# A change to a kernel

A Trainium2 kernel in raw Bass. Each change is traced through the code before it is run; then its result is given, and at the end why.

## The inputs

The reference program's inputs, by name, type and shape:

~~~text
x: float32 [12500, 128]
src: int32 [200000]
dst: int32 [200000]
edge_weight1: float32 [200000, 1]
L0_gnn_W1: float32 [256, 256]
L0_gnn_b1: float32 [256]
L0_gnn_W2: float32 [512, 128]
L0_gnn_b2: float32 [128]
L1_gnn_W_in: float32 [128, 128]
L1_gnn_b_in: float32 [128]
L1_gnn_Wq: float32 [2, 128, 128]
L1_gnn_bq: float32 [2, 128]
L1_gnn_Wk: float32 [2, 128, 128]
L1_gnn_bk: float32 [2, 128]
L1_gnn_Wv: float32 [2, 128, 128]
L1_gnn_bv: float32 [2, 128]
L1_gnn_We: float32 [2, 1, 128]
L1_gnn_Wskip: float32 [2, 128, 128]
L1_gnn_bskip: float32 [2, 128]
L1_gnn_Wbeta: float32 [2, 384, 1]
L1_gnn_bn_gamma: float32 [2, 128]
L1_gnn_bn_beta: float32 [2, 128]
~~~

## The kernel

This version passes the check below. Parts that the changes do not touch are left out, as marked.

~~~python
from contextlib import ExitStack, contextmanager
import concourse.bass as bass
from concourse import mybir
ALU = mybir.AluOpType
ACT = mybir.ActivationFunctionType
AX_X = mybir.AxisListType.X
F32 = mybir.dt.float32
I32 = mybir.dt.int32
P = 128
N = 12500
E = 200000
D = 128
HID = 256
HEADS = 4
C = D // HEADS
# ... lines 16 to 18 left out
NB = -(-N // P)
NP = NB * P
CH = 16
GR = 4
KG = CH // GR
STEPS = -(-(-(-E // P) + NB - 1) // (P)) * P
STEPS = STEPS if STEPS % (2 * CH) == 0 else STEPS + CH
NC_ = STEPS // CH
PAIRS = NC_ // 2
SJ = STEPS // P
GB = 7
NG = NB // GB
GN = GB * P
QW = D + HEADS
AW = HEADS * (C + 2)
MW = D + 1
RING = 2 * CH
PW = 3 * P + 4
RK = 3
HK = 5
assert NB % GB == 0 and NC_ % 2 == 0 and SJ * P == STEPS
class Chain:
    def __init__(self, eng, sem):
        self.eng, self.sem, self.base, self.n = eng, sem, 0, 0
    def link(self, ins):
        self.n += 1
        ins.then_inc(self.sem, 1)
        self.eng.wait_ge(self.sem, self.base + self.n)
    def mark(self, ins):
        self.n += 1
        ins.then_inc(self.sem, 1)
        return self.n
    def need(self, mark):
        self.eng.wait_ge(self.sem, self.base + mark)
# ... lines 53 to 61 left out
def room(nc, phase):
    with ExitStack() as ctx:
        def sb(name, shape, dt=F32):
            return ctx.enter_context(nc.sbuf_tensor(f"{phase}_{name}", shape, dt))
        def psum(name, shape):
            return ctx.enter_context(nc.psum_tensor(f"{phase}_{name}", shape, F32))
# ... lines 68 to 71 left out
        yield sb, psum, sem
# ... lines 73 to 78 left out
def declare(nc, t, ctx):
    def dram(name, shape, dt=F32):
        return nc.dram_tensor(name, shape, dt, kind="Internal").ap()
    def sb(name, shape, dt=F32):
        return ctx.enter_context(nc.sbuf_tensor(name, shape, dt))
# ... lines 84 to 88 left out
    t.step_d = dram("step_records", [STEPS, HK])
# ... lines 90 to 104 left out
def declare_sums(nc, t, ctx):
    t.acc = ctx.enter_context(nc.sbuf_tensor("sums", [P, NB * AW], F32))
    t.qreg = ctx.enter_context(nc.sbuf_tensor("query_table", [P, NB * QW], F32))
def setup_phase(nc, t, src, dst, wgt):
    with room(nc, "setup") as (sb, psum, sem):
# ... lines 110 to 139 left out
        both = sb("both", [P, SJ])
        srec = sb("srec", [P, SJ, HK])
        erec = sb("erec", [P, NC_, RK * CH])
        srec_i = sb("srec_i", [P, NC_, CH], I32)
        ps = psum("ps_turn", [P, 4, 512])
# ... lines 145 to 162 left out
        with nc.Block() as block:
# ... lines 164 to 196 left out
            def _(pool):
# ... lines 198 to 202 left out
                def gather(out, table, index, j):
                    pool.indirect_dma_start(out[:, j, :], None, table,
                                            bass.IndirectOffsetOnAxis(ap=index[:, j:j + 1], axis=0)).then_inc(rows_in, 16)
# ... lines 206 to 265 left out
            def _(pe):
                pe.wait_ge(recs_ready, 1)
                for j in range(SJ):
                    if j >= 4:
                        pe.wait_ge(copied, j - 3)
                    for k, rows_f in enumerate((rel, wrow, dead, sf)):
                        last = pe.transpose(ps[:, j % 4, P * k:P * k + P], rows_f[:, j, :], t.ident[:, :])
                    last.then_inc(turned, 1)
            @block.scalar
            def _(act):
                per = P // CH
                for j in range(SJ):
                    act.wait_ge(turned, j + 1)
                    act.activation(
                        erec[:, per * j:per * j + per, :].rearrange("p c (k t) -> p k c t", k=RK),
                        ps[:, j % 4, 0:RK * P].rearrange("p (k c t) -> p k c t", k=RK, c=per), ACT.Copy)
                    act.activation(srec_i[:, per * j:per * j + per, :],
                                   ps[:, j % 4, RK * P:4 * P].rearrange("p (c t) -> p c t", c=per),
# ... lines 284 to 286 left out
def rows_of_turn(table, g):
    return block_rows(table)[:, bass.ds(g * GB, GB), :]
def sums_of_turn(t, g, width):
    return t.acc[:, bass.ds(g * (GB * width), GB * width)].rearrange("p (j w) -> p j w", w=width)
def staggered(eng, front, back, chain=None, per=0):
# ... lines 292 to 299 left out
    last = NG // 2 - 1
    front(turn(last, 1))
    back(turn(last, 0))
    back(turn(last, 1))
# ... lines 304 to 307 left out
class Norm:
# ... lines 309 to 315 left out
    def moments(self, dve, chain, x, h):
        for j in range(GB):
            last = dve.bn_stats(self.stats[:, j, :], x[:, j, :])
        chain.link(last)
        dve.sem_inc(self.go_aggr, 1)
        for j in range(GB):
            last = dve.bn_aggr(self.mv[:, h, j, :], self.stats[:, j, :])
        chain.link(last)
# ... lines 324 to 332 left out
    def apply(self, act, n, h, y, x):
        act.wait_ge(self.ln_ready, n + 1)
        for j in range(GB):
            last = act.activation(y[:, j, :], x[:, j, :], ACT.Relu, bias=self.shift[:, h, j:j + 1],
                                  scale=self.rstd[:, h, j:j + 1])
        return last
def x_of_turn(t, n):
    return t.qreg[:, bass.ds(n * GN, GN)].rearrange("p (j d) -> p j d", d=D)
def norm_phase(nc, t, x):
    with room(nc, "norm") as (sb, psum, sem):
# ... lines 343 to 384 left out
def sage_edges(nc, t, table, tag):
    with room(nc, tag) as (sb, psum, sem):
        msg = sb("msg", [P, RING, MW])
        sel = sb("sel", [P, RING, P])
# ... lines 389 to 391 left out
        ps = psum("ps_sums", [P, 4, 512])
# ... lines 393 to 396 left out
        gathered = [sem(f"gathered{k}") for k in range(2 * KG)]
        rec_used, ps_used = sem("rec_used"), sem("ps_used")
        sel_ready, sums_ready, chain_v = sem("sel_ready"), sem("sums_ready"), sem("chain_v")
        with nc.Block() as block:
            @block.sync
            def _(sp):
                with sp.Fori(0, PAIRS) as g:
                    for h in range(2):
                        c = g * 2 + h
                        sp.wait_ge(sums_ready, KG * c + KG)
                        sp.dma_start(src[:, h, :], t.src_d[:, bass.ds(c, 1), :]).then_inc(src_in[h], 16)
                        sp.wait_ge(rec_used, c + 1)
                        sp.dma_start(rec[:, h, :], t.edge_d[:, bass.ds(c, 1), :]).then_inc(rec_in[h], 16)
                        sp.dma_start(blk[:, h, :], t.b_d[bass.ds(c, 1), :]).then_inc(blk_in[h], 16)
            @block.gpsimd
            def _(pool):
                pool.wait_ge(zeroed, 2)
                with pool.Fori(0, PAIRS) as g:
                    for h in range(2):
                        c = g * 2 + h
                        pool.wait_ge(src_in[h], 16 * g + 16)
                        for k in range(KG):
                            pool.wait_ge(sums_ready, KG * c + k + 1)
                            pool.sem_inc(go_p, 1)
                            for i in range(GR):
                                slot = h * CH + k * GR + i
                                pool.indirect_dma_start(
                                    msg[:, slot, 0:D], None, table,
                                    bass.IndirectOffsetOnAxis(ap=src[:, h, k * GR + i:k * GR + i + 1], axis=0)).then_inc(gathered[h * KG + k], 16)
            @block.vector
            def _(dve):
                chain = Chain(dve, chain_v)
                dve.memset(t.acc[:, :], 0.0).then_inc(zeroed, 1)
                dve.memset(msg[:, :, D:MW], 1.0).then_inc(zeroed, 1)
                dve.wait_ge(zeroed, 2)
                dve.sem_inc(rec_used, 2)
                dve.sem_inc(ps_used, 2)
                regs = [dve.alloc_register(f"{tag}_block{i}") for i in range(CH)]
                with chain.turns(PAIRS, 2 * CH) as g:
                    for h in range(2):
                        c = g * 2 + h
                        dve.wait_ge(rec_in[h], 16 * g + 16)
                        for k in range(KG):
                            place = rec[:, h, k * GR:k * GR + GR]
                            dve.tensor_tensor(sel[:, h * CH + k * GR:h * CH + k * GR + GR, :],
                                              bc(t.iota[:, :], 1, [P, GR, P]), bc(place, 2, [P, GR, P]),
                                              ALU.is_equal).then_inc(sel_ready, 1)
# ... lines 444 to 446 left out
                        at = [dve.snap(r, min_val=0, max_val=NB - 1) for r in regs]
                        for k in range(KG):
                            dve.wait_ge(sums_ready, KG * c + k + 1 + 2 * KG)
                            for i in range(GR):
                                a = t.acc[:, bass.ds(at[k * GR + i] * MW, MW)]
                                part = ps[:, 2 * (k % 2) + i // 2, (i % 2) * MW:(i % 2) * MW + MW]
                                chain.link(dve.tensor_tensor(a, a, part, ALU.add))
                            dve.sem_inc(ps_used, 1)
                        dve.sem_inc(rec_used, 1)
            @block.tensor
            def _(pe):
                pe.sem_inc(sums_ready, 2 * KG)
                with pe.Fori(0, PAIRS) as g:
                    for h in range(2):
                        for k in range(KG):
                            n = g * (2 * KG) + (h * KG + k + 1)
                            pe.wait_ge(sel_ready, n)
                            pe.wait_ge(gathered[h * KG + k], 16 * GR * g + 16 * GR)
                            pe.wait_ge(ps_used, n)
                            for i in range(GR):
                                slot = h * CH + k * GR + i
                                last = pe.matmul(ps[:, 2 * (k % 2) + i // 2, (i % 2) * MW:(i % 2) * MW + MW],
                                                 sel[:, slot, :], msg[:, slot, :], start=True, stop=True)
                            last.then_inc(sums_ready, 1)
SPLIT = ((0, 512), (512, GN))
def sage_dense(nc, t, w1, b1, w2, b2):
    with room(nc, "sage_dense") as (sb, psum, sem):
# ... lines 474 to 484 left out
        ps = psum("ps_in", [P, 4 * 512])
        psh = psum("ps_hid", [P, 2, 1024])
# ... lines 487 to 490 left out
        with nc.Block() as block:
# ... lines 492 to 503 left out
            def _(dve):
                chain = Chain(dve, chain_v)
                dve.wait_ge(w_in, 80)
                def average(n):
                    a = sums_of_turn(t, n, MW)
                    iv = t.inv[:, bass.ds(n * GB, GB)]
# ... lines 510 to 515 left out
                def take_own(n):
                    dve.wait_ge(nbr_ready, n + 2)
                    dve.wait_ge(stored, 32 * n + 32)
                    dve.tensor_tensor(own[:, :, :], ps[:, 0:GB * 2 * D].rearrange("p (j w) -> p j w", j=GB)[:, :, 0:D],
# ... lines 520 to 527 left out
            def _(pe):
                def turn_rows(n):
# ... lines 530 to 533 left out
                    for j in range(GB):
                        last = pe.transpose(psh[:, 1, P * j:P * j + P], mean[:, j, :], t.ident[:, :])
                    last.then_inc(turned, 1)
                def hidden(n):
                    pe.wait_ge(copied, n * 2 + 2)
                    for c in range(2):
                        for lo, hi in SPLIT:
                            for s, rows in ((0, hT), (1, aT)):
                                last = pe.matmul(psh[:, c, lo:hi], w1s[:, s, P * c:P * c + P], rows[:, lo:hi],
                                                 start=(s == 0), stop=(s == 1))
                        last.then_inc(hid_ready, 1)
                    pe.wait_ge(hid_copied, n * 2 + 2)
                def project(n):
                    pe.wait_ge(own_ready, n + 1)
                    for j in range(GB):
                        for c in range(2):
                            last = pe.matmul(ps[:, 2 * D * j:2 * D * j + 2 * D], hid[:, c, P * j:P * j + P],
                                             w2s[:, c, :, :].rearrange("k s o -> k (s o)"), start=(c == 0), stop=(c == 1))
                    last.then_inc(out_ready, 1)
# ... lines 553 to 562 left out
            def _(act):
# ... lines 564 to 571 left out
                def take_nbr(n):
                    act.wait_ge(out_ready, n + 1)
                    act.wait_ge(stored, 32 * n + 32)
                    act.activation(nbr[:, :, :], ps[:, 0:GB * 2 * D].rearrange("p (j w) -> p j w", j=GB)[:, :, D:2 * D],
# ... lines 576 to 591 left out
def sage_output(nc, t, w_in_, b_in_):
    with room(nc, "sage_output") as (sb, psum, sem):
# ... lines 594 to 607 left out
        ps = psum("ps_turn", [P, 1024])
        psw = psum("ps_win", [P, 1024])
# ... lines 610 to 617 left out
        with nc.Block() as block:
# ... lines 619 to 630 left out
            def _(dve):
# ... lines 632 to 634 left out
                def front(turn):
                    n, h, g = turn
                    link(dve.tensor_tensor(y[:, h, :, :], sums_of_turn(t, n, MW)[:, :, 0:D],
                                           bc(t.inv[:, bass.ds(n * GB, GB)], 2, full), ALU.mult))
# ... lines 639 to 657 left out
            def _(pe):
                pe.sem_inc(turned, 1)
                pe.wait_ge(w_in, 32)
                def body(turn):
# ... lines 662 to 664 left out
                    for j in range(GB):
                        last = pe.transpose(ps[:, P * j:P * j + P], hn[:, j, :], t.ident[:, :])
                    last.then_inc(turned, 1)
                    pe.wait_ge(copied, n + 2)
                    pe.wait_ge(res_ready, n + 1)
                    for lo, hi in SPLIT:
                        last = pe.matmul(psw[:, lo:hi], ws[:, :], hT[:, lo:hi], start=True, stop=True)
                    last.then_inc(prod_ready, 1)
                in_order(pe, body)
            @block.scalar
            def _(act):
# ... lines 676 to 685 left out
                def back(turn):
# ... lines 687 to 695 left out
                    act.activation(hT[:, :], ps[:, 0:GN], ACT.Copy).then_inc(copied, 1)
# ... lines 697 to 700 left out
                    act.dma_start(t.hT_d[:, bass.ds(n * GN, GN)], res[:, :]).then_inc(stored, 16)
# ... lines 702 to 707 left out
def conv_project(nc, t, layer, a):
    with room(nc, f"project{layer}") as (sb, psum, sem):
# ... lines 710 to 715 left out
        ps = psum("ps_proj", [P, GB, 512])
# ... lines 717 to 720 left out
        with nc.Block() as block:
            @block.sync
            def _(sp):
# ... lines 724 to 727 left out
                with sp.Fori(0, NG // 2) as g:
                    for h in range(2):
                        n = g * 2 + h
                        sp.wait_ge(proj_ready, n * 2 + 2)
                        sp.dma_start(hT[:, h, :], t.hT_d[:, bass.ds(n * GN, GN)]).then_inc(h_in[h], 16)
            @block.tensor
            def _(pe):
                pe.wait_ge(w_in, 16 * 7)
                pe.sem_inc(proj_ready, 4)
                with pe.Fori(0, NG // 2) as g:
                    for h in range(2):
                        n = g * 2 + h
                        pe.wait_ge(h_in[h], 16 * g + 16)
                        for s, (lo, hi) in enumerate(PARTS):
                            pe.wait_ge(kv_ready, n * 2 + s + 1)
                            for j in range(lo, hi):
                                last = pe.matmul(ps[:, j, 0:3 * D], hT[:, h, P * j:P * j + P],
                                                 ws[:, :, :].rearrange("k s o -> k (s o)"), start=True, stop=True)
                            last.then_inc(proj_ready, 1)
            @block.vector
            def _(dve):
# ... lines 749 to 752 left out
                with chain.turns(NG // 2, 8) as g:
                    for h in range(2):
                        n = g * 2 + h
                        rows = t.qreg[:, bass.ds(n * (GB * QW), GB * QW)].rearrange("p (j w) -> p j w", w=QW)
                        for s, (lo, hi) in enumerate(PARTS):
                            part = [P, hi - lo, D]
                            dve.wait_ge(proj_ready, n * 2 + s + 5)
                            m = chain.mark(dve.scalar_tensor_tensor(rows[:, lo:hi, 0:D], ps[:, lo:hi, 0:D], SCALE,
# ... lines 761 to 763 left out
                            dve.tensor_tensor(kv[:, h, lo:hi, :], ps[:, lo:hi, D:3 * D],
                                              bc(bs[:, 1:3, :].rearrange("p k d -> p (k d)"), 1, [P, hi - lo, 2 * D]),
                                              ALU.add).then_inc(kv_ready, 1)
                            chain.need(m)
# ... lines 768 to 770 left out
                                              AX_X, ALU.add).then_inc(q_ready, 1)
            @block.scalar
            def _(act):
                for h in range(2):
                    act.sem_inc(stored[h], 16)
                with act.Fori(0, NG // 2) as g:
                    for h in range(2):
                        n = g * 2 + h
                        act.wait_ge(kv_ready, n * 2 + 4)
                        act.dma_start(rows_of_turn(t.kv_d, n), kv[:, h, :, :]).then_inc(stored[h], 16)
                for h in range(2):
# ... lines 782 to 787 stand in the diff
        kv = sb("kv", [P, RING, 2 * D])
        sel = sb("sel", [P, RING, P])
        selT = sb("selT", [P, KG, GR * P])
        src = sb("src", [P, 2, CH], I32)
        rec = sb("rec", [P, 2, RK * CH])
        blk = sb("blk", [1, 2, CH], I32)
        pen = sb("pen", [HR, 2, PW])
        stp = sb("stp", [HEADS, 2, CH, HK])
        prod = sb("prod", [P, 2, GR, D])
        score = sb("score", [P, HEADS, CH])
        qwe = sb("qwe", [P, HEADS, CH])
# ... lines 799 to 806 left out
        sides = sb("sides", [HEADS, 2, CH])
        picked = sb("picked", [HR, 2, CH])
        side = sb("side", [HR, 2])
        newtop = sb("newtop", [HEADS, 1])
        drop = sb("drop", [HEADS, 1])
        fac = sb("fac", [HEADS, 1])
        facm = sb("facm", [HEADS, HEADS])
        node = sb("node", [HEADS, P])
        rescale = sb("rescale", [P, HEADS])
        pv = sb("pv", [P, CH, HEADS, C + 2])
        away = sb("away", [P, 2, GR, P])
# ... lines 818 to 824 stand in the diff
        psSides = psM[0:HR, 160:160 + 2 * CH]
        psFac = psM[:, 192:192 + HEADS]
        psExp = psM[:, 196:196 + HR]
        rec_in, blk_in, src_in, place_in = (
            [sem(f"{k}{h}") for h in range(2)] for k in ("rec_in", "blk_in", "src_in", "place_in"))
        gathered = [sem(f"gathered{k}") for k in range(2 * KG)]
        ready, go_v, go_p, go_t, chain_v = (sem(k) for k in ("ready", "go_v", "go_p", "go_t", "chain_v"))
        scored, rec_used, blk_used, away_ready = (sem(k) for k in ("scored", "rec_used", "blk_used", "away_ready"))
        sel_ready, selT_ready, awayT_ready, place_used, q_ready, q_used = (
            sem(k) for k in ("sel_ready", "selT_ready", "awayT_ready", "place_used", "q_ready", "q_used"))
        rows_ready, ends_ready, ends_summed, sides_ready, sides_spread, drop_ready, fac_exp, fac_ready, fac_spread = (
            sem(k) for k in ("rows_ready", "ends_ready", "ends_summed", "sides_ready", "sides_spread", "drop_ready",
# ... lines 837 to 842 stand in the diff
            with loop as g:
                stages(chunk(g, 1), chunk(g, 0))
                stages(chunk(g + 1, 0), chunk(g, 1))
            stages(chunk(PAIRS - 1, 1), chunk(PAIRS - 1, 0))
            stages(None, chunk(PAIRS - 1, 1))
        with nc.Block() as block:
            @block.sync
            def _(sp):
                with sp.Fori(0, PAIRS) as g:
                    for h in range(2):
                        c = g * 2 + h
                        sp.wait_ge(scored, c + 1)
                        sp.dma_start(src[:, h, :], t.src_d[:, bass.ds(c, 1), :]).then_inc(src_in[h], 16)
                        sp.wait_ge(rec_used, c + 1)
                        sp.dma_start(rec[:, h, :], t.edge_d[:, bass.ds(c, 1), :]).then_inc(rec_in[h], 16)
                        for k in range(HEADS):
                            sp.dma_start(pen[CH * k:CH * k + CH, h, :], t.pen_d[bass.ds(c * CH, CH), :]).then_inc(rec_in[h], 16)
                        sp.dma_start(stp[:, h, :, :], t.step_d[bass.ds(c * CH, CH), :].partition_broadcast(HEADS)).then_inc(rec_in[h], 16)
                        sp.wait_ge(place_used, c + 1)
                        sp.dma_start(place[:, h, :], t.place_d[bass.ds(c, 1), :].rearrange("a n -> (a n)")
                                     .partition_broadcast(P)).then_inc(place_in[h], 16)
                        sp.wait_ge(blk_used, c + 1)
                        sp.dma_start(blk[:, h, :], t.b_d[bass.ds(c, 1), :]).then_inc(blk_in[h], 16)
            @block.gpsimd
            def _(pool):
                with pool.Fori(0, PAIRS) as g:
                    for h in range(2):
                        c = g * 2 + h
                        pool.wait_ge(src_in[h], 16 * g + 16)
                        for k in range(KG):
                            pool.wait_ge(pv_ready, KG * c + k + 1)
                            pool.sem_inc(go_p, 1)
                            for i in range(GR):
                                j = k * GR + i
                                pool.indirect_dma_start(
                                    kv[:, h * CH + j, :], None, t.kv_d,
                                    bass.IndirectOffsetOnAxis(ap=src[:, h, j:j + 1], axis=0)).then_inc(gathered[h * KG + k], 16)
            @block.vector
            def _(dve):
                chain = Chain(dve, chain_v)
                link, mark, need = chain.link, chain.mark, chain.need
                regs = [dve.alloc_register(f"{tag}_sumblock{i}") for i in range(CH)]
# ... lines 885 to 891 stand in the diff
                def multiply(a, k):
                    c, h, g = a
                    lo = h * CH + k * GR
                    if k == 0:
                        dve.wait_ge(rec_in[h], 96 * g + 96)
                    dve.wait_ge(q_ready, KG * c + k + 1 + KG)
                    dve.wait_ge(gathered[h * KG + k], 16 * GR * g + 16 * GR)
                    return mark(dve.tensor_tensor(
                        prod[:, k % 2, :, :].rearrange("p (b s) d -> p b s d", s=2), query(a, k)[:, :, :, 0:D],
                        kv[:, lo:lo + GR, 0:D].rearrange("p (b s) d -> p b s d", s=2), ALU.mult))
                def score_sum(a, k, multiplied):
                    need(multiplied)
                    return mark(dve.tensor_reduce(score[:, :, k * GR:k * GR + GR].rearrange("p h i -> p i h"),
                                                  prod[:, k % 2, :, :].rearrange("p i (h c) -> p i h c", h=HEADS),
                                                  AX_X, ALU.add))
                def edge_term(a, k):
                    c, h, g = a
                    w = rec[:, h, CH + k * GR:CH + k * GR + GR].rearrange("p (b s) -> p b s", s=2)
                    dve.tensor_tensor(qwe[:, :, k * GR:k * GR + GR].rearrange("p h (b s) -> p b s h", s=2),
                                      query(a, k)[:, :, :, D:QW], bc(w, 3, [P, 2, 2, HEADS]), ALU.mult).then_inc(q_used, 1)
                def weigh(b, k):
                    c, h, g = b
                    lo, j = h * CH + k * GR, k * GR
                    dve.tensor_tensor(pv[:, j:j + GR, :, 0:C],
                                      kv[:, lo:lo + GR, D:2 * D].rearrange("p i (h c) -> p i h c", h=HEADS),
                                      pv[:, j:j + GR, :, C:C + 1].to_broadcast([P, GR, HEADS, C]),
                                      ALU.mult).then_inc(pv_ready, 1)
# ... lines 919 to 1002 stand in the diff
                    m2 = mark(dve.tensor_tensor_scan(fromright[:, CH - 1::-1], step[3][:, ::-1],
                                                     psEnds[:, 2 * CH - 1:CH - 1:-1], -BIG, ALU.add, ALU.max))
                    need(m1)
                    m1 = mark(dve.tensor_tensor(sides[:, 0, :], fromleft[:, 0:CH], step[0], ALU.add))
                    need(m2)
                    dve.tensor_tensor(sides[:, 1, :], fromright[:, 1:CH + 1], step[2], ALU.add).then_inc(sides_ready, 1)
                    need(m1)
# ... lines 1010 to 1025 stand in the diff
                    m = mark(dve.scalar_tensor_tensor(top[:, :], pen[:, h, P + 1:2 * P + 1], side[:, 0:1], run[:, :],
                                                      ALU.add, ALU.max))
                    need(m)
                    m = mark(dve.scalar_tensor_tensor(top[:, :], pen[:, h, 2 * P + 1:3 * P + 1], side[:, 1:2], top[:, :],
# ... lines 1030 to 1043 stand in the diff
                    dve.tensor_tensor(pv[:, :, :, C + 1], p, bc(rec[:, h, CH:2 * CH], 2, [P, CH, HEADS]), ALU.mult)
                    dve.wait_ge(fac_spread, c + 1)
# ... lines 1046 to 1056 stand in the diff
                    pe.wait_ge(blk_in[h], 16 * g + 16)
                    pe.sem_inc(go_t, 1)
                    pe.load(regs, blk[0:1, h, :])
                    return loaded()
                def loaded():
                    return [pe.snap(r, min_val=0, max_val=NB - 1) for r in regs]
                def queries(a, k, at):
                    c, h, g = a
                    pe.wait_ge(selT_ready, KG * c + k + 1)
                    pe.wait_ge(q_used, KG * c + k + 1)
                    for i in range(GR):
                        last = pe.matmul(psQ[:, 2 * (k % 2) + i // 2, (i % 2) * QW:(i % 2) * QW + QW],
# ... lines 1069 to 1101 stand in the diff
                              start=True, stop=True).then_inc(sides_spread, 1)
                    if following is not None:
                        at = blocks_of(following)
                        queries(following, 0, at)
                    pe.wait_ge(fac_ready, c + 1)
                    pe.sem_inc(go_t, 1)
                    pe.matmul(psFac, node[:, :], facm[:, :], start=True, stop=True).then_inc(fac_spread, 1)
                    pe.wait_ge(expo_ready, c + 1)
                    pe.sem_inc(go_t, 1)
                    pe.transpose(psExp, expo[:, :], t.ident[0:HR, 0:HR]).then_inc(expo_turned, 1)
                    if following is not None:
                        queries(following, 1, at)
                    return at
                at = blocks_of(chunk(0, 0))
                queries(chunk(0, 0), 0, at)
                queries(chunk(0, 0), 1, at)
                at = stages(chunk(0, 0), None, at, chunk(0, 1))
                with pe.Fori(0, PAIRS - 1) as g:
# ... lines 1120 to 1127 stand in the diff
                def select(a, k):
# ... lines 1129 to 1135 stand in the diff
                        act.activation(away[:, k % 2, i, :], t.iota[:, :], ACT.Abs, bias=rec[:, h, j:j + 1],
                                       scale=-1.0).then_inc(away_ready, 1)
                    act.wait_ge(away_ready, CH * c + GR * k + GR)
                    act.activation(sel[:, lo:lo + GR, :], away[:, k % 2, :, :], ACT.Relu, bias=1.0,
                                   scale=-1.0).then_inc(sel_ready, 1)
                def select_turned(a, k):
                    c, h, g = a
                    if k == 0:
                        act.wait_ge(place_in[h], 16 * g + 16)
                    act.activation(awayT[:, k % 2, :], place[:, h, k * GR * P:k * GR * P + GR * P], ACT.Abs,
                                   bias=t.minus[:, 0:1]).then_inc(awayT_ready, 1)
                    act.wait_ge(awayT_ready, KG * c + k + 1)
                    act.wait_ge(q_ready, KG * c + k + 1)
                    act.activation(selT[:, k, :], awayT[:, k % 2, :], ACT.Relu, bias=1.0,
                                   scale=-1.0).then_inc(selT_ready, 1)
                    if k == KG - 1:
                        act.sem_inc(place_used, 1)
                def stages(a, following):
                    c, h, g = a
                    for k in range(KG):
                        select(a, k)
                    if following is not None:
                        for k in range(KG):
# ... lines 1159 to 1163 left out
                for k in range(KG):
                    select_turned(chunk(0, 0), k)
                stages(chunk(0, 0), chunk(0, 1))
                with act.Fori(0, PAIRS - 1) as g:
                    stages(chunk(g, 1), chunk(g + 1, 0))
                    stages(chunk(g + 1, 0), chunk(g + 1, 1))
                stages(chunk(PAIRS - 1, 1), None)
def conv_combine(nc, t, layer, a):
    with room(nc, f"combine{layer}") as (sb, psum, sem):
# ... lines 1173 to 1185 left out
        psX = psum("ps_skip", [P, 1024])
        psO = psum("ps_out", [P, 1024])
        psL = psum("ps_logit", [P, 1024])
# ... lines 1189 to 1193 left out
        with nc.Block() as block:
            @block.sync
            def _(sp):
# ... lines 1197 to 1202 left out
                with sp.Fori(0, NG // 2) as g:
                    for h in range(2):
                        sp.wait_ge(skip_ready, g * 2 + h + 1)
                        sp.dma_start(hT[:, h, :], t.hT_d[:, bass.ds((g * 2 + h) * GN, GN)]).then_inc(h_in[h], 16)
            @block.vector
            def _(dve):
# ... lines 1209 to 1214 left out
                def front(turn):
                    n, h, g = turn
                    s = sums_of_turn(t, n, AW).rearrange("p j (h w) -> p j h w", h=HEADS)
                    o = out[:, h, :, :, :]
                    link(dve.tensor_scalar(rden[:, h, :, :], s[:, :, :, C], 1e-20, None, ALU.max))
                    m = chain.mark(dve.reciprocal(rden[:, h, :, :], rden[:, h, :, :]))
# ... lines 1221 to 1224 left out
                    chain.need(m)
                    dve.tensor_tensor(o, o, bc(rden[:, h, :, :], 3, full4), ALU.mult).then_inc(out_ready, 1)
                def back(turn):
# ... lines 1228 to 1233 left out
                    dve.tensor_tensor(t.qreg[:, bass.ds(n * GN, GN)], outT[:, h, :], dif[:, h, :], ALU.add).then_inc(mixed, 1)
# ... lines 1235 to 1237 left out
            def _(pe):
# ... lines 1239 to 1242 left out
                def body(turn):
# ... lines 1244 to 1246 left out
                    for lo, hi in SPLIT:
                        last = pe.matmul(psX[:, lo:hi], wskip[:, :], hT[:, h, lo:hi], start=True, stop=True)
                    last.then_inc(skip_ready, 1)
                    pe.wait_ge(out_ready, n + 1)
                    pe.wait_ge(copied, n + 2)
                    for j in range(GB):
                        last = pe.transpose(psO[:, P * j:P * j + P], out[:, h, j, :, :].rearrange("p h c -> p (h c)"),
                                            t.ident[:, :])
                    last.then_inc(turned, 1)
                    pe.wait_ge(copied, n + 3)
                    pe.wait_ge(gate_ready, n + 1)
                    for lo, hi in SPLIT:
                        pe.matmul(psL[:, lo:hi], wall[:, 0, :], outT[:, h, lo:hi], start=True, stop=False)
                        last = pe.matmul(psL[:, lo:hi], wall[:, 1, :], xrT[:, h, lo:hi], start=False, stop=True)
                    last.then_inc(logit_ready, 1)
# ... lines 1262 to 1278 left out
STAT = 500
assert N % STAT == 0
def conv_norm(nc, t, layer, a, out):
    final = layer == LAYERS - 1
    with room(nc, f"batch_norm{layer}") as (sb, psum, sem):
# ... lines 1284 to 1296 left out
        ps = psum("ps_turn", [P, 1024])
# ... lines 1298 to 1300 left out
        with nc.Block() as block:
            @block.sync
            def _(sp):
                sp.dma_start(gamma[:, :], a["L1_gnn_bn_gamma"][layer].rearrange("(d a) -> d a", a=1)).then_inc(w_in, 16)
                sp.dma_start(beta[:, :], a["L1_gnn_bn_beta"][layer].rearrange("(d a) -> d a", a=1)).then_inc(w_in, 16)
                with sp.Fori(0, NG) as g:
                    sp.wait_ge(x_used, g + 1)
                    sp.dma_start(hT[:, :], t.hT_d[:, bass.ds(g * GN, GN)]).then_inc(x_in, 16)
# ... lines 1309 to 1311 left out
            def _(dve):
# ... lines 1313 to 1316 left out
                for j in range(N // STAT):
                    last = dve.bn_stats(stats[:, j, :], t.qreg[:, STAT * j:STAT * j + STAT])
                link(last)
# ... lines 1320 to 1325 left out
                with dve.Fori(0, NG) as g:
                    dve.wait_ge(rel_ready, g + 1)
                    dve.tensor_scalar(cen[:, :], t.qreg[:, bass.ds(g * GN, GN)], mv[:, 0:1], mul[:, 0:1],
# ... lines 1329 to 1336 left out
                    if final:
                        dve.wait_ge(turned, g + 2)
                        dve.wait_ge(stored, 16 * g + 16)
                        dve.tensor_tensor(res[:, :, :], x1[:, :, :], ps[:, 0:GN].rearrange("p (j d) -> p j d", j=GB),
# ... lines 1341 to 1346 left out
            def _(pe):
                if final:
                    pe.sem_inc(turned, 1)
                    with pe.Fori(0, NG) as g:
                        pe.wait_ge(new_ready, g + 2)
                        pe.wait_ge(x_used, g + 1)
                        for j in range(GB):
                            last = pe.transpose(ps[:, P * j:P * j + P], new[:, P * j:P * j + P], t.ident[:, :])
                        last.then_inc(turned, 1)
            @block.scalar
            def _(act):
# ... lines 1358 to 1362 left out
                with act.Fori(0, NG) as g:
# ... lines 1364 to 1369 left out
                    else:
                        act.wait_ge(new_ready, g + 2)
                        act.dma_start(t.hT_d[:, bass.ds(g * GN, GN)], new[:, :]).then_inc(stored, 16)
# ... lines 1373 to 1387 left out
    a.update(x=x, src=src, dst=dst, edge_weight1=wgt)
# ... lines 1389 to 1417 left out
~~~

## The check

Each version is built for the chip and then run in the instruction-level simulator with its race detector on. The run must end, and the outputs must be finite and agree with the reference within bounds. A version can fail by a data race, a semaphore race, a deadlock, NaN or inf, wrong values, a read of memory that it has not written, or a refusal by the build. The simulator fills memory that was never written with NaN and refuses most reads of bytes that still belong to an earlier tile. The race detector takes semaphore waits and drains, with what follows from them, as order. Queue order serves between TensorE's matmuls and transposes, except in the row-tile case below; on another engine it does not order a compute instruction's write after an earlier compute instruction's read, whatever the distance. It also counts as data races, when nothing orders them, two engines on one PSUM bank and 32-partition quadrant, reads included; two matmuls from different row tiles of one tiling mode into one bank and quadrant; and two Pool instructions in which different Q7 cores both read or both write the same 16 partitions, the cores being counted from each operand's start partition. A wait on an engine's compute instruction covers its earlier compute instructions. Most reads of SBUF or PSUM bytes last written under another tensor's name are refused, padding included.

## Change 1, to the kernel above

~~~diff
--- before.py
+++ after.py
@@ -782,6 +782,9 @@
                     act.wait_ge(stored[h], 16 * (NG // 2) + 16)
 def chunk(g, half):
     return g * 2 + half, half, g
+PAIR = 2
+KP = CH // PAIR
+BANKS = 3
 def conv_edges(nc, t, tag):
     with room(nc, tag) as (sb, psum, sem):
         HR = HEADS * CH
@@ -818,7 +821,7 @@
         place = sb("place", [P, 2, CH * P])
         awayT = sb("awayT", [P, 2, GR * P])
         psQ = psum("ps_query", [P, 4, 512])
-        psC = psum("ps_sums", [P, 2, 512])
+        psC = psum("ps_sums", [P, BANKS, 512])
         psM = psum("ps_small", [P, 512])
         rows = psM[0:HR, 0:P]
         psEnds = psM[0:HEADS, P:P + 2 * CH]
@@ -837,6 +840,8 @@
                              "fac_exp", "fac_ready", "fac_spread"))
         below_ready, expo_ready, expo_turned, pv_ready, sums_ready, ps_used = (
             sem(k) for k in ("below_ready", "expo_ready", "expo_turned", "pv_ready", "sums_ready", "ps_used"))
+        def sums_of(step):
+            return psC[:, step // PAIR % BANKS, (step % PAIR) * AW:(step % PAIR) * AW + AW]
         def pipeline(eng, stages, chain=None, per=0):
             stages(chunk(0, 0), None)
             loop = chain.turns(PAIRS - 1, per) if chain else eng.Fori(0, PAIRS - 1)
@@ -885,7 +890,7 @@
                 link(dve.memset(t.acc[:, :], 0.0))
                 link(dve.memset(fromleft[:, :], -BIG))
                 link(dve.memset(fromright[:, :], -BIG))
-                for s, n in ((scored, 2), (rec_used, 2), (blk_used, 2), (pv_ready, 2 * KG), (q_used, 2), (ps_used, 1)):
+                for s, n in ((scored, 2), (rec_used, 2), (blk_used, 2), (pv_ready, 2 * KG), (q_used, 2), (ps_used, 2)):
                     dve.sem_inc(s, n)
                 def query(a, k):
                     return psQ[:, 2 * (k % 2):2 * (k % 2) + 2, 0:2 * QW].rearrange("p b (s w) -> p b s w", s=2)
@@ -919,84 +924,89 @@
                 def rescaled(b, at):
                     a = t.acc[:, bass.ds(at[0] * AW, AW)].rearrange("p (h w) -> p h w", h=HEADS)
                     return mark(dve.tensor_tensor(a, a, bc(rescale[:, :], 2, [P, HEADS, C + 2]), ALU.mult))
-                def add(b, k, i, at, before):
-                    c, h, g = b
-                    if i == 0:
-                        dve.wait_ge(sums_ready, KG * c + k + 1 + 2 * KG)
-                    if before is not None:
-                        need(before)
-                    a = t.acc[:, bass.ds(at[k * GR + i] * AW, AW)]
-                    done = mark(dve.tensor_tensor(a, a, psC[:, i // 2, (i % 2) * AW:(i % 2) * AW + AW], ALU.add))
-                    if i == GR - 1:
-                        need(done)
-                        dve.sem_inc(ps_used, 1)
-                    return done
                 def stages(a, b):
-                    done = None
-                    if b is not None:
-                        weigh(b, 0)
-                    if a is not None:
+                    before = [None]
+                    def add(k, i):
+                        if b is None:
+                            return
+                        step = k * GR + i
+                        j = step // PAIR
+                        if step % PAIR == 0:
+                            dve.wait_ge(sums_ready, KP * b[0] + (j + 1 + 2 * KP))
+                        if step > 0 and step % PAIR == 0:
+                            dve.wait_ge(ps_used, KP * b[0] + (j + 2))
+                        else:
+                            need(before[0])
+                        acc = t.acc[:, bass.ds(at[step] * AW, AW)]
+                        ins = dve.tensor_tensor(acc, acc, sums_of(step), ALU.add)
+                        if step % PAIR < PAIR - 1:
+                            before[0] = mark(ins)
+                        else:
+                            ins.then_inc(ps_used, 1)
+                    if a is None:
+                        for k in range(KG):
+                            weigh(b, k)
+                    else:
                         c, h, g = a
+                        if b is not None:
+                            weigh(b, 0)
                         m = multiply(a, 0)
+                        if b is not None:
+                            weigh(b, 1)
                         score_sum(a, 0, m)
                         edge_term(a, 0)
                     if b is not None:
-                        weigh(b, 1)
                         dve.wait_ge(blk_in[b[1]], 16 * b[2] + 16)
                         dve.sem_inc(go_v, 1)
                         dve.load(regs, blk[0:1, b[1], :])
                         at = [dve.snap(r, min_val=0, max_val=NB - 1) for r in regs]
                         dve.sem_inc(blk_used, 1)
-                        done = rescaled(b, at)
-                    for k in (1, 2):
-                        if a is not None:
-                            m = multiply(a, k)
-                        if b is not None and k == 2:
-                            weigh(b, 2)
-                        if b is not None:
-                            done = add(b, k - 1, 0, at, done)
-                        if a is not None:
-                            r = score_sum(a, k, m)
-                        if b is not None:
-                            done = add(b, k - 1, 1, at, done)
-                        if a is not None:
-                            edge_term(a, k)
-                        if b is not None:
-                            done = add(b, k - 1, 2, at, done)
-                            done = add(b, k - 1, 3, at, done)
+                        before[0] = rescaled(b, at)
                     if a is None:
+                        for k in range(KG):
+                            for i in range(GR):
+                                add(k, i)
+                        return
+                    m = multiply(a, 1)
+                    add(0, 0)
+                    score_sum(a, 1, m)
+                    add(0, 1)
+                    edge_term(a, 1)
+                    add(0, 2)
+                    m = multiply(a, 2)
+                    add(0, 3)
+                    if b is not None:
+                        weigh(b, 2)
+                    add(1, 0)
+                    score_sum(a, 2, m)
+                    add(1, 1)
+                    edge_term(a, 2)
+                    add(1, 2)
+                    m = multiply(a, 3)
+                    add(1, 3)
+                    if b is not None:
                         weigh(b, 3)
-                        for k in (2, 3):
-                            for i in range(GR):
-                                done = add(b, k, i, at, done)
-                        return
-                    step = [stp[:, h, :, n] for n in range(HK)]
-                    m = multiply(a, 3)
                     edge_term(a, 3)
                     r = score_sum(a, 3, m)
+                    step = [stp[:, h, :, n] for n in range(HK)]
                     dve.wait_ge(q_used, KG * c + KG + 2)
                     need(r)
                     m = mark(dve.tensor_tensor(score[:, :, :], score[:, :, :], qwe[:, :, :], ALU.add))
                     need(m)
                     dve.tensor_tensor(score[:, :, :], score[:, :, :],
                                       bc(rec[:, h, 2 * CH:3 * CH], 1, [P, HEADS, CH]), ALU.add).then_inc(scored, 1)
-                    if b is not None:
-                        weigh(b, 3)
                     dve.wait_ge(rows_ready, c + 1)
                     m = mark(dve.tensor_tensor_scan(fwd[:, :], pen[:, h, 0:P], rows, -BIG, ALU.add, ALU.max))
-                    if b is not None:
-                        done = add(b, 2, 0, at, done)
+                    add(2, 0)
                     need(m)
                     m = mark(dve.tensor_tensor_scan(run[:, ::-1], pen[:, h, P:0:-1], fwd[:, ::-1], -BIG, ALU.add, ALU.max))
-                    if b is not None:
-                        done = add(b, 2, 1, at, done)
+                    add(2, 1)
                     need(m)
                     dve.tensor_scalar(ends[:, 0, :], t.hsel[:, :], run[:, P - 1:P], None, ALU.mult)
                     dve.tensor_scalar(ends[:, 1, :], t.hsel[:, :], run[:, 0:1], None, ALU.mult).then_inc(ends_ready, 1)
-                    if b is not None:
-                        done = add(b, 2, 2, at, done)
-                        done = add(b, 2, 3, at, done)
+                    add(2, 2)
                     dve.tensor_scalar(node[:, :], t.iota[0:HEADS, :], step[4][:, 0:1], None, ALU.is_equal)
+                    add(2, 3)
                     dve.wait_ge(ends_summed, c + 1)
                     m1 = mark(dve.tensor_tensor_scan(fromleft[:, 1:CH + 1], step[1], psEnds[:, 0:CH], fromleft[:, 0:1],
                                                      ALU.add, ALU.max))
@@ -1010,16 +1020,15 @@
                     m = mark(dve.tensor_tensor(newtop[:, :], fromright[:, 0:1], sides[:, 0, 0:1], ALU.max))
                     need(m)
                     m = mark(dve.tensor_tensor(drop[:, :], fromleft[:, 0:1], newtop[:, :], ALU.subtract))
-                    if b is not None:
-                        done = add(b, 3, 0, at, done)
+                    add(3, 0)
                     need(m)
                     dve.tensor_scalar(drop[:, :], drop[:, :], 0.0, None, ALU.min).then_inc(drop_ready, 1)
                     dve.tensor_copy(fromleft[:, 0:1], fromleft[:, CH:CH + 1])
+                    add(3, 1)
                     dve.wait_ge(sides_spread, c + 1)
                     m = mark(dve.tensor_tensor(picked[:, :, :], psSides.rearrange("p (s t) -> p s t", s=2),
                                                bc(t.tsel[:, :], 1, [HR, 2, CH]), ALU.mult))
-                    if b is not None:
-                        done = add(b, 3, 1, at, done)
+                    add(3, 2)
                     need(m)
                     m = mark(dve.tensor_reduce(side[:, :], picked[:, :, :], AX_X, ALU.add))
                     need(m)
@@ -1030,14 +1039,11 @@
                                                       ALU.add, ALU.max))
                     need(m)
                     dve.tensor_tensor(below[:, :], rows, top[:, :], ALU.subtract).then_inc(below_ready, 1)
-                    if b is not None:
-                        done = add(b, 3, 2, at, done)
+                    add(3, 3)
                     dve.wait_ge(fac_exp, c + 1)
                     m = mark(dve.tensor_scalar(fac[:, :], fac[:, :], -1.0, None, ALU.add))
                     need(m)
                     dve.tensor_scalar(facm[:, :], t.ident[0:HEADS, 0:HEADS], fac[:, 0:1], None, ALU.mult).then_inc(fac_ready, 1)
-                    if b is not None:
-                        done = add(b, 3, 3, at, done)
                     dve.wait_ge(expo_turned, c + 1)
                     p = psExp.rearrange("p (h i) -> p i h", h=HEADS)
                     dve.tensor_copy(pv[:, :, :, C], p)
@@ -1046,11 +1052,11 @@
                     m = mark(dve.tensor_scalar(rescale[:, :], psFac, 1.0, None, ALU.add))
                     need(m)
                     dve.sem_inc(rec_used, 1)
-                pipeline(dve, stages, chain, 2 * (2 * KG + 1 + CH + 14))
+                pipeline(dve, stages, chain, 2 * (2 * KG + 1 + CH - KP + 14))
             @block.tensor
             def _(pe):
                 pe.sem_inc(q_ready, KG)
-                pe.sem_inc(sums_ready, 2 * KG)
+                pe.sem_inc(sums_ready, 2 * KP)
                 regs = [pe.alloc_register(f"{tag}_queryblock{i}") for i in range(CH)]
                 def blocks_of(a):
                     c, h, g = a
@@ -1069,33 +1075,37 @@
                                          selT[:, k, P * i:P * i + P],
                                          t.qreg[:, bass.ds(at[k * GR + i] * QW, QW)], start=True, stop=True)
                     last.then_inc(q_ready, 1)
-                def sums(b, k):
+                def sums(b, pairs):
                     if b is None:
                         return
                     c, h, g = b
-                    pe.wait_ge(pv_ready, KG * c + k + 1 + 2 * KG)
-                    pe.wait_ge(sel_ready, KG * c + k + 1)
-                    pe.wait_ge(ps_used, KG * c + k + 1)
-                    for i in range(GR):
-                        j = k * GR + i
-                        last = pe.matmul(psC[:, i // 2, (i % 2) * AW:(i % 2) * AW + AW], sel[:, h * CH + j, :],
-                                         pv[:, j, :, :].rearrange("p h w -> p (h w)"), start=True, stop=True)
-                    last.then_inc(sums_ready, 1)
+                    for j in pairs:
+                        if j % (GR // PAIR) == 0:
+                            k = j // (GR // PAIR)
+                            pe.wait_ge(pv_ready, KG * c + k + 1 + 2 * KG)
+                            pe.wait_ge(sel_ready, KG * c + k + 1)
+                        if j != 2:
+                            pe.wait_ge(ps_used, KP * c + (j + 1 if j < 2 else j))
+                        for step in range(PAIR * j, PAIR * j + PAIR):
+                            last = pe.matmul(sums_of(step), sel[:, h * CH + step, :],
+                                             pv[:, step, :, :].rearrange("p h w -> p (h w)"), start=True, stop=True)
+                        last.then_inc(sums_ready, 1)
                 def stages(a, b, at, following):
                     c = a[0]
-                    sums(b, 0)
+                    sums(b, (0, 1))
                     queries(a, 2, at)
-                    sums(b, 1)
+                    sums(b, (2, 3))
                     queries(a, 3, at)
-                    sums(b, 2)
+                    sums(b, (4, 5))
                     pe.wait_ge(scored, c + 1 + 2)
                     pe.sem_inc(go_t, 1)
                     pe.transpose(rows, score[:, :, :].rearrange("p h t -> p (h t)"), t.ident[:, :]).then_inc(rows_ready, 1)
+                    sums(b, (6,))
                     pe.wait_ge(ends_ready, c + 1)
                     pe.sem_inc(go_t, 1)
                     pe.matmul(psEnds[:, 0:CH], ends[:, 0, :], t.tsel[:, :], start=True, stop=True)
                     pe.matmul(psEnds[:, CH:2 * CH], ends[:, 1, :], t.tsel[:, :], start=True, stop=True).then_inc(ends_summed, 1)
-                    sums(b, 3)
+                    sums(b, (7,))
                     pe.wait_ge(sides_ready, c + 1)
                     pe.sem_inc(go_t, 1)
                     pe.matmul(psSides, t.hselT[:, :], sides[:, :, :].rearrange("p s t -> p (s t)"),
@@ -1120,8 +1130,7 @@
                     at = stages(chunk(g, 1), chunk(g, 0), loaded(), chunk(g + 1, 0))
                     at = stages(chunk(g + 1, 0), chunk(g, 1), at, chunk(g + 1, 1))
                 stages(chunk(PAIRS - 1, 1), chunk(PAIRS - 1, 0), loaded(), None)
-                for k in range(KG):
-                    sums(chunk(PAIRS - 1, 1), k)
+                sums(chunk(PAIRS - 1, 1), range(KP))
             @block.scalar
             def _(act):
                 act.sem_inc(place_used, 2)
@@ -1129,7 +1138,7 @@
                     c, h, g = a
                     if k == 0:
                         act.wait_ge(rec_in[h], 96 * g + 96)
-                    act.wait_ge(sums_ready, KG * c + k + 1)
+                    act.wait_ge(sums_ready, KP * c + (k + 1) * (GR // PAIR))
                     lo = h * CH + k * GR
                     for i in range(GR):
                         j = k * GR + i
~~~

### Trace

1. Hunks in the diff's order.
- New constants PAIR = 2, KP = 8, BANKS = 3.
- `psC` grows from 2 to 3 banks.
- `sums_of(step)` maps a step to bank `step // 2 % 3` and a half of width AW = 136.
- The initial `ps_used` count goes from 1 to 2.
- DVE `stages` is rewritten: `add` works in pairs, and `weigh` and `multiply` move.
- The chain's turn count changes from `CH` to `CH - KP`.
- PE starts `sums_ready` at 16, and `sums` takes pair numbers.
- PE stages issue pairs (0,1), (2,3), (4,5), (6), (7); the tail issues `range(KP)`.
- ACT `select` waits on `KP * c + (k + 1) * 2`.

2. PSUM space. `psQ` takes 4 banks, `psC` 3 and `psM` 1, which is 8. The Trainium skill's PSUM page gives 8 banks of 2 KiB per partition. Nothing persistent sits in PSUM, since `sage_dense` alone fills it with 4 + 4 banks. Two halves of 136 fp32 make 1088 bytes, inside one bank. It fits exactly.

3. Can PE overwrite a bank that DVE still reads? After DVE finishes pair j of chunk c, `ps_used` = 2 + 8c + j + 1. Pairs 0 to 7 use banks 0,1,2,0,1,2,0,1, and the next chunk starts again at bank 0.
- j = 0: bank 0 was last read by pair 6 of c-1, which gives 8c + 1. The wait is 8c + 1.
- j = 1: bank 1, pair 7 of c-1, 8c + 2. The wait is 8c + 2.
- j = 2: bank 2, pair 5 of c-1, 8c. No wait, but PE has already passed 8c + 2.
- j = 3: bank 0, pair 0 of c, 8c + 3. The wait is 8c + 3.
- j = 7: bank 1, pair 4 of c, 8c + 7. The wait is 8c + 7.

For c = 0 the initial 2 satisfies j = 0 and 1, and j = 3 needs the first real pair. The increment is on the second add of the pair, so it covers the first. Each bank is therefore released before reuse, and no two engines meet in one.

4. Does DVE read before the matmuls land? `sums_ready` after pair j is 16 + 8c + j + 1, and the wait is `KP * b[0] + (j + 1 + 2 * KP)`, the same number. The increment sits on the pair's second matmul, and TensorE matmuls complete in program order by the skill's TensorE page. Odd steps need no wait of their own.

5. ACT reuse of `sel`. Chunk c overwrites slots used by chunk c-2, whose pair 2k+1 gives 16 + 8(c-2) + 2k + 2 = 8c + 2k + 2. The wait equals that for every k.

6. Are successive adds into `t.acc` ordered when the block is the same?
- Step 0 waits for the mark of `rescaled`.
- An odd step does `need(before[0])`, the even step's mark.
- Even step 2j waits for `ps_used` at 8c + j + 2, which is pair j-1 exactly: 2 + 8c + (j-1) + 1.

At the chunk boundary, `rescaled` may touch the block of the previous step 15, and the removed `need(done)` used to cover that. After `add(3, 3)` comes `m = mark(dve.tensor_scalar(fac[:, :] ...` with `need(m)`, later on DVE than the add. A wait on a later instruction covers earlier ones, so this closes.

7. The last add of the last chunk only increments `ps_used`, with nothing after it on DVE. Is the next phase's read of `t.acc` ordered? The block's exit is not printed. However, `conv_project` ends its DVE body with a `tensor_reduce` carrying `.then_inc(q_ready, 1)`; no printed line on any engine of that block awaits the final increment, and the next phase follows. The same kind of ending therefore rests on the block boundary in both places. A small uncertainty remains.

8. Semaphore order on `ps_used`. All increments come from DVE. Pair j's increment cannot fire before pair j-1's, because DVE itself waits for pair j-1 first; pair 0 follows pair 7 through step 6's `need`. The starting 2 precedes every add. Each threshold is met by one set of increments.

9. Chain count per stage with both a and b: `multiply` 4, `score_sum` 4, `rescaled` 1, first adds of pairs 8. The others are score+qwe, fwd, run, two end scans, sides, newtop, drop, picked, side, two tops, fac and rescale: 14. The sum is 31, and `2 * (2 * KG + 1 + CH - KP + 14)` = 62 for two stages. It agrees.

10. Moved `multiply` and `prod`. `multiply(a, 2)` writes prod half 0, last read by `score_sum(a, 0)`. `score_sum(a, 1)` did `need` on multiply 1, issued after `score_sum(a, 0)`, so that read is finished, including with b None. `multiply(a, 3)` writes half 1, read by `score_sum(a, 1)`; `need` for multiply 2, issued later, covers it. For `psQ`, `edge_term(a, k)` still follows `multiply(a, k)` and releases with 2 + 4c + k + 1, while `queries` at k+2 awaits 4c + k + 3. These agree.

11. Moved `weigh`. `weigh(b, 1)` now precedes `score_sum(a, 0)`. It writes `pv` slots 4 to 7, last read by PE for chunk b-1, all of whose pairs DVE awaited in the previous stage. Its weights in column C were copied at that stage's end, before a `need(m)`. `pv_ready` still rises in k order, so the Pool gather threshold 4c + k + 1 keeps its meaning. The rewrite of column C at stage end follows `add(3, 2)`, which awaited pair 7, so PE no longer reads it.

12. Deadlock in a middle stage.
- PE pairs 0 and 1 need only last stage's adds and `weigh` 0.
- `queries(a, 2)` needs `edge_term(a, 0)`, issued before any add.
- Pair 2 needs `weigh` 1; pair 3 needs pair 0 added.
- `multiply(a, 3)` waits for `queries(a, 3)`, which needs `edge_term(a, 1)`, already issued.
- Pairs 4 and 5 need `weigh` 2 and pairs 1 and 2 added, all before `scored`.
- Pair 6 needs `weigh` 3 and pair 3 added, both before `scored`, so PE reaches the `ends` matmul.
- Pair 7 needs pair 4, added before `ends_ready`. DVE's `sides_spread` wait then finds PE past pair 7.

In the tail all weights and `rescaled` come first, then adds and matmuls alternate freely. No cycle appears.

13. `psM` neighbours. Pair 6 now sits between the rows transpose and the `ends` matmuls, but writes only `psC`. The `psM` matmuls keep their waits: `ends_ready` after the rows scans, `sides_ready` after the end scans, `fac_ready` after `below`. `add(3, 3)` ahead of `fac_exp` alters none of these.

14. Weighing. The riskiest new access is PE's unwaited pair 2, closed by the threshold 8c + 2 already passed at pair 1. Next is `rescaled` after the last add, closed by the `need(m)` on `fac`. The unseen block exit leaves a small doubt. The forecast is that the version passes.

Verdict before the run: it passes the check (chance of passing: 88 in 100).

### Result

The version passed the check.

## Why change 1 passed

A near version failed with a data race:

~~~text
PsumBankConflict: PSUM bank conflict (core 0): DVE READ(conv0_ps_sums) and the earlier PE WRITE(conv0_ps_sums) both use PSUM bank 5, partitions 0-31, and nothing orders them: the earlier instruction is PE instruction #4148 and engine DVE is only synchronized with PE instructions through #4146.
Prior Instruction I-5482 :  PE Matmult out=[dt.float32@conv0_ps_sums_set+784:[[1536, 128], [1, 136]]] in=[dt.float32@conv0_pv_set+680:[[2176, 128], [1, 136]], dt.float32@conv0_sel_set+640:[[4096, 128], [1, 128]]] start_tensor_calc=True stop_tensor_calc=True tile_size=(128, 128) tile_position=(0, 0) 
[cut]
~~~

From that version to this one (the hunks that bear on the fault; 4 others are left out):

~~~diff
--- before.py
+++ after.py
@@ -783,7 +783,7 @@
 def chunk(g, half):
     return g * 2 + half, half, g
-def sums_part(ps, k, i):
-    slot = (k % 2) * GR + i
-    return ps[:, slot // 3, (slot % 3) * AW:(slot % 3) * AW + AW]
+PAIR = 2
+KP = CH // PAIR
+BANKS = 3
 def conv_edges(nc, t, tag):
     with room(nc, tag) as (sb, psum, sem):
@@ -841,4 +841,6 @@
         below_ready, expo_ready, expo_turned, pv_ready, sums_ready, ps_used = (
             sem(k) for k in ("below_ready", "expo_ready", "expo_turned", "pv_ready", "sums_ready", "ps_used"))
+        def sums_of(step):
+            return psC[:, step // PAIR % BANKS, (step % PAIR) * AW:(step % PAIR) * AW + AW]
         def pipeline(eng, stages, chain=None, per=0):
             stages(chunk(0, 0), None)
@@ -928,14 +930,15 @@
                         if b is None:
                             return
-                        n = KG * b[0] + k
-                        if i == 0:
-                            dve.wait_ge(sums_ready, n + 1 + 2 * KG)
-                            if k > 0:
-                                dve.wait_ge(ps_used, n + 2)
-                        if k == i == 0 or i > 0:
+                        step = k * GR + i
+                        j = step // PAIR
+                        if step % PAIR == 0:
+                            dve.wait_ge(sums_ready, KP * b[0] + (j + 1 + 2 * KP))
+                        if step > 0 and step % PAIR == 0:
+                            dve.wait_ge(ps_used, KP * b[0] + (j + 2))
+                        else:
                             need(before[0])
-                        acc = t.acc[:, bass.ds(at[k * GR + i] * AW, AW)]
-                        ins = dve.tensor_tensor(acc, acc, sums_part(psC, k, i), ALU.add)
-                        if i < GR - 1:
+                        acc = t.acc[:, bass.ds(at[step] * AW, AW)]
+                        ins = dve.tensor_tensor(acc, acc, sums_of(step), ALU.add)
+                        if step % PAIR < PAIR - 1:
                             before[0] = mark(ins)
                         else:
@@ -1073,31 +1076,35 @@
                                          t.qreg[:, bass.ds(at[k * GR + i] * QW, QW)], start=True, stop=True)
                     last.then_inc(q_ready, 1)
-                def sums(b, k):
+                def sums(b, pairs):
                     if b is None:
                         return
                     c, h, g = b
-                    pe.wait_ge(pv_ready, KG * c + k + 1 + 2 * KG)
-                    pe.wait_ge(sel_ready, KG * c + k + 1)
-                    pe.wait_ge(ps_used, KG * c + k + 1)
-                    for i in range(GR):
-                        j = k * GR + i
-                        last = pe.matmul(sums_part(psC, k, i), sel[:, h * CH + j, :],
-                                         pv[:, j, :, :].rearrange("p h w -> p (h w)"), start=True, stop=True)
-                    last.then_inc(sums_ready, 1)
+                    for j in pairs:
+                        if j % (GR // PAIR) == 0:
+                            k = j // (GR // PAIR)
+                            pe.wait_ge(pv_ready, KG * c + k + 1 + 2 * KG)
+                            pe.wait_ge(sel_ready, KG * c + k + 1)
+                        if j != 2:
+                            pe.wait_ge(ps_used, KP * c + (j + 1 if j < 2 else j))
+                        for step in range(PAIR * j, PAIR * j + PAIR):
+                            last = pe.matmul(sums_of(step), sel[:, h * CH + step, :],
+                                             pv[:, step, :, :].rearrange("p h w -> p (h w)"), start=True, stop=True)
+                        last.then_inc(sums_ready, 1)
                 def stages(a, b, at, following):
                     c = a[0]
-                    sums(b, 0)
+                    sums(b, (0, 1))
                     queries(a, 2, at)
-                    sums(b, 1)
+                    sums(b, (2, 3))
                     queries(a, 3, at)
-                    sums(b, 2)
+                    sums(b, (4, 5))
                     pe.wait_ge(scored, c + 1 + 2)
                     pe.sem_inc(go_t, 1)
                     pe.transpose(rows, score[:, :, :].rearrange("p h t -> p (h t)"), t.ident[:, :]).then_inc(rows_ready, 1)
-                    sums(b, 3)
+                    sums(b, (6,))
                     pe.wait_ge(ends_ready, c + 1)
                     pe.sem_inc(go_t, 1)
                     pe.matmul(psEnds[:, 0:CH], ends[:, 0, :], t.tsel[:, :], start=True, stop=True)
                     pe.matmul(psEnds[:, CH:2 * CH], ends[:, 1, :], t.tsel[:, :], start=True, stop=True).then_inc(ends_summed, 1)
+                    sums(b, (7,))
                     pe.wait_ge(sides_ready, c + 1)
                     pe.sem_inc(go_t, 1)
~~~

The risk is a `psC` bank holding sums of two release groups. The message applies the checker's rule: PE and DVE on one bank and quadrant need an order. The PSUM page states it too, whatever the columns.

In the near version `slot // 3` put steps 0 to 2 in bank 0, 3 to 5 in bank 1, and 6 and 7 in bank 2, so bank 1 held step 3 of group 0 and steps 4 and 5 of group 1. PE waited only for `KG * c + k + 1`; at k = 1 that is 4c + 2, already met when chunk c begins, so group 1 could be written while DVE still read group 0. The message fits: +784 is 512 + 272, bank 1, third place; `pv`+680 is 5 × 136, step 5. Bank 5 is `psC` bank 1 after `psQ`'s four. The read is likely step 3's, issued after `multiply(a, 2)`, whose `q_ready` wait would give the order through #4146.

Now `step // PAIR % BANKS` gives each pair a bank, and `pe.wait_ge(ps_used, KP * c + (j + 1 if j < 2 else j))` awaits the pair that last used it. Pair 2 needs 8c, covered by pair 1's 8c + 2.

On a chip. No chip run of this version is shown, and a pass in the simulator leaves that open.

The trace in hindsight. The forecast was right. Step 3 decided it: bank by bank, each threshold is the count of the last pair in that bank; the recount agrees for j = 0 to 7. Step 12 is false in "need only last stage's adds and `weigh` 0": pair 0 also waits for `pe.wait_ge(sel_ready, KG * c + k + 1)`, 4c + 1 from ACT. No cycle follows, since `select` at k = 0 waits for `sums_ready` 8c + 2, reached by pair 1 of chunk c - 2. Step 7 guessed "a `tensor_reduce`", for the operation's name is left out, and rested on the unprinted block exit; the pass settles that doubt for the simulator only.

To carry over. When PSUM sums are repacked, list which release group each bank holds, and check that the writer's threshold covers the last reader of that bank, not merely of those columns.
